# A change to a kernel

A Trainium2 kernel in Tile for eight cores. Each change is traced through the code before it is run; then its result is given, and at the end why.

## The inputs

From the reference program:

~~~python
kernel_name = 'mk_metaformer_d1_conv_nchw256_42d1e8'
~~~

The reference program's inputs, by name, type and shape, before any split over the cores:

~~~text
x: bfloat16 [4, 256, 64, 64]
L0_conv_wq: bfloat16 [64, 256]
L0_conv_bq: bfloat16 [64]
L0_conv_wk: bfloat16 [64, 256]
L0_conv_bk: bfloat16 [64]
L0_conv_wv: bfloat16 [256, 256]
L0_conv_bv: bfloat16 [256]
L0_ffn_attention_mask: bfloat16 [8, 1, 1, 4096]
L0_ffn_wr: bfloat16 [256, 1]
L0_ffn_br: bfloat16 [1]
L0_ffn_w1: bfloat16 [256, 1024]
L0_ffn_b1: bfloat16 [1024]
L0_ffn_w2: bfloat16 [1024, 256]
L0_ffn_b2: bfloat16 [256]
~~~

## The kernel

This version passes the check below. Lines that stand in the diff are not repeated here, as marked.

~~~python
from contextlib import ExitStack
import concourse.bass as bass
from concourse import mybir
from concourse.masks import make_identity
from concourse.libnrt import PhysicalAddress, get_dma_mask_from_physical, logical_to_physical_core_id
F32 = mybir.dt.float32
BF = mybir.dt.bfloat16
ALU = mybir.AluOpType
ACTF = mybir.ActivationFunctionType
AX = mybir.AxisListType
GROUPS = [list(range(8))]
NROUND = 6
KVW = 4 * 258 + 2 * 128
PE = mybir.EngineType.PE
DVE = mybir.EngineType.DVE
ACT = mybir.EngineType.Activation
POOL = mybir.EngineType.Pool
SP = mybir.EngineType.SP
def route(arm, rank):
    phys = logical_to_physical_core_id(arm.logical - arm.logical % 8 + rank, arm.node_id_4)
    pa = PhysicalAddress.from_phys(phys, node_id=arm.node_id_4)
    return dict(pid=pa.pnc, routing_id=pa.rid, dma_engine_mask=get_dma_mask_from_physical(int(arm) % 128, phys))
def arrivals(arm, senders):
    me = int(arm) % 128
    base = arm.logical - arm.logical % 8
    total = 0
    for r in senders:
        src = logical_to_physical_core_id(base + r, arm.node_id_4)
        total += bin(get_dma_mask_from_physical(src, me)).count("1")
    return total
def input_shard_spec():
# ... lines 32 to 38 stand in the diff
    wq, bq = ins["L0_conv_wq"], ins["L0_conv_bq"]
    wk = ins["L0_conv_wk"]
    wv, bv = ins["L0_conv_wv"], ins["L0_conv_bv"]
    wr, br = ins["L0_ffn_wr"], ins["L0_ffn_br"]
    w1, b1 = ins["L0_ffn_w1"], ins["L0_ffn_b1"]
    w2, b2 = ins["L0_ffn_w2"], ins["L0_ffn_b2"]
    pid_s = nc.sync.partition_id()
    pid_v = nc.vector.partition_id()
    half = pid_s % 2
    batch_v = pid_v // 2
    with ExitStack() as es:
        cp = es.enter_context(tc.sbuf_pool(name="const", bufs=1))
        wp = es.enter_context(tc.sbuf_pool(name="work", bufs=2))
        att = tc.sbuf_pool(name="att", bufs=1)
        at = att.__enter__()
        pre = tc.sbuf_pool(name="pre", bufs=1)
        pp = pre.__enter__()
        wvs = pp.tile([128, 2, 256], BF, name="wvs")
        nc.scalar.dma_start(out=wvs[:], in_=wv[:, :].rearrange("(t p) c -> p t c", p=128))
        wqk = pp.tile([128, 256], BF, name="wqk")
        nc.scalar.dma_start(out=wqk[0:64, :], in_=wk[:, :])
        nc.scalar.dma_start(out=wqk[64:128, :], in_=wq[:, :])
        xs = pp.tile([128, 2, 2048], BF, name="xs")
        for g in range(4):
            nc.sync.dma_start(
# ... lines 64 to 78 stand in the diff
        nc.sync.dma_start(out=w2s[:], in_=w2[:, :].rearrange("(t p) d -> p t d", p=128))
        b1s = cp.tile([128, 8], BF, name="b1s")
        nc.sync.dma_start(out=b1s[:], in_=b1[:].rearrange("(t p) -> p t", p=128), allow_slow_non_contiguous=True)
        b2s = cp.tile([128, 2], BF, name="b2s")
# ... lines 83 to 88 stand in the diff
        nc.gpsimd.memset(ones[:], 1.0)
        nhalf = cp.tile([128, 8], F32, name="nhalf")
        nc.gpsimd.memset(nhalf[:], -0.5)
        kvo = [at.tile([128, KVW], BF, name=f"kvo{g}") for g in range(4)]
        kvr = [at.tile([128, KVW], BF, name=f"kvr{g}") for g in range(4)]
        for g in range(4):
            nc.gpsimd.memset(kvo[g][:, 0:1032].rearrange("p (a b) -> p a b", b=258)[:, :, 256:258], 1.0)
        def v_of(mt):
            t = (kvo if mt < 16 else kvr)[(mt % 16) // 4]
            return t[:, (mt % 4) * 258 : (mt % 4) * 258 + 257]
        def k_of(pair):
            t = (kvo if pair < 8 else kvr)[(pair % 8) // 2]
            return t[:, 1032 + (pair % 2) * 128 : 1032 + (pair % 2) * 128 + 128]
        qT = cp.tile([128, 2048], BF, name="qT")
        xT = at.tile([128, 16, 256], F32, name="xT")
        uT = cp.tile([128, 2, 2048], BF, name="uT")
        baseT = cp.tile([128, 2, 2048], BF, name="baseT")
        uu = cp.tile([128, 16, 256], BF, name="uu")
# ... lines 107 to 237 stand in the diff
                for g in range(4):
# ... lines 239 to 275 stand in the diff
                (recv,) = cc.sems
# ... lines 277 to 307 stand in the diff
                nc.vector.tensor_scalar(
                    out=uu[:, ti, :], in0=tt[:, nt, :], scalar1=mv[:, nt, 0:1], scalar2=ve[:, nt : nt + 1],
# ... lines 310 to 355 stand in the diff
        alls = [ap_.tile([128, 2, 8, 512], BF, name=f"all{ch}") for ch in range(4)]
# ... lines 357 to 379 stand in the diff
                            py[dh][:], lhsT=w2s[:, ht, dh * 128 : (dh + 1) * 128], rhs=hT[:, ht, :],
                            start=(ht == 0), stop=(ht == 7),
                        )
                for ht in range(8):
                    ph = psf.tile([128, 512], F32, name="ph", bufs=2)
                    for h in range(2):
                        nc.tensor.matmul(
# ... lines 387 to 402 stand in the diff
                wq = cp.tile([128, NROUND, 32], F32, name="wq")
                nc.vector.tensor_scalar(
                    out=wq[:, 0, :].rearrange("p (a b) -> p a b", b=16), in0=every[:, bass.ds(batch_v * 2, 2), :],
                    scalar1=binv[:], scalar2=0.5, op0=ALU.mult, op1=ALU.add,
                )
                wn = cp.tile([128, 16], F32, name="wn")
                lo = lo0
                for r in range(NROUND):
                    cm = wp.tile([128, 15, 32], BF, name="cm")
                    nc.vector.scalar_tensor_tensor(
                        out=cm[:], in0=wq[:, r, :].unsqueeze(1).to_broadcast([128, 15, 32]), scalar=lo[:],
                        in1=grid[:].unsqueeze(2).to_broadcast([128, 15, 32]), op0=ALU.subtract, op1=ALU.is_gt,
                    )
                    cnt = wp.tile([128, 15], BF, name="cnt")
                    with nc.allow_low_precision(reason="counts up to 32 are exact"):
                        nc.vector.reduce_sum(cnt[:], cm[:], axis=AX.X)
                    yield
                    lo16 = wp.tile([128, 1], F32, name="lo16")
                    nc.vector.tensor_scalar(out=lo16[:], in0=lo[:], scalar1=16.0, scalar2=None, op0=ALU.mult)
                    if r + 1 < NROUND:
                        nc.vector.tensor_scalar(
                            out=wq[:, r + 1, :], in0=wq[:, r, :], scalar1=16.0, scalar2=None, op0=ALU.mult
                        )
                    else:
                        nc.vector.tensor_scalar(
                            out=wn[:], in0=wmine[:], scalar1=binv[:], scalar2=0.5, op0=ALU.mult, op1=ALU.add
                        )
# ... lines 430 to 436 stand in the diff
                    nc.vector.tensor_scalar(
                        out=ind[:], in0=pc[:], scalar1=2046.5, scalar2=lo16[:], op0=ALU.is_gt, op1=ALU.add, accum_out=lo2[:]
                    )
                    lo = lo2
# ... lines 441 to 460 stand in the diff
                        return
# ... lines 462 to 506 stand in the diff
~~~

## The check

Each version is built for the chip and then run in the instruction-level simulator with its race detector on. The run must end, and the outputs must be finite and agree with the reference within bounds. A version can fail by a data race, a semaphore race, a deadlock, NaN or inf, wrong values, a read of memory that it has not written, or a refusal by the build. The simulator fills memory that was never written with NaN and refuses most reads of bytes that still belong to an earlier tile. Tile gives a tile its slot at its first write; tiles of one tag take their slots in the order in which the code first writes them, while other ready work may be reordered; a deadlock over slots is found when the kernel is built. The race detector takes semaphore waits and drains, with what follows from them, as order. Queue order serves between TensorE's matmuls and transposes, except in the row-tile case below; on another engine it does not order a compute instruction's write after an earlier compute instruction's read, whatever the distance. It also counts as data races, when nothing orders them, two engines on one PSUM bank and 32-partition quadrant, reads included; two matmuls from different row tiles of one tiling mode into one bank and quadrant; and two Pool instructions in which different Q7 cores both read or both write the same 16 partitions, the cores being counted from each operand's start partition. A wait on an engine's compute instruction covers its earlier compute instructions. Most reads of SBUF or PSUM bytes last written under another tensor's name are refused, padding included.

## Change 1, to the kernel above

~~~diff
--- before.py
+++ after.py
@@ -32,7 +32,7 @@
     return {"x": (("core_a", "core_b"), None, None, None)}
 def kernel(tc, ins, outs):
     nc = tc.nc
-    with tc.manual_schedule(engines={PE}):
+    with tc.manual_schedule(engines={PE, DVE, ACT, POOL}):
         _kernel(tc, nc, ins, outs)
 def _kernel(tc, nc, ins, outs):
     x, out = ins["x"], outs[0]
@@ -64,15 +64,15 @@
                 out=xs[:, :, g * 512 : (g + 1) * 512].rearrange("p h (a b) -> p h a b", b=64),
                 in_=x[0].rearrange("(h p) a b -> p h a b", p=128)[:, :, bass.ds(half * 32 + g * 8, 8), :],
             )
+        bqd = cp.tile([128, 1], BF, name="bqd")
+        nc.sync.dma_start(out=bqd[0:64, :], in_=bq[:].unsqueeze(1))
+        nc.sync.dma_start(out=bqd[64:128, :], in_=bq[:].unsqueeze(1))
         bvb = cp.tile([128, 256], BF, name="bvb")
-        nc.scalar.dma_start(out=bvb[:], in_=bv[:].partition_broadcast(128))
-        bqd = cp.tile([128, 1], BF, name="bqd")
-        nc.scalar.dma_start(out=bqd[0:64, :], in_=bq[:].unsqueeze(1))
-        nc.scalar.dma_start(out=bqd[64:128, :], in_=bq[:].unsqueeze(1))
+        nc.sync.dma_start(out=bvb[:], in_=bv[:].partition_broadcast(128))
         wrb = cp.tile([128, 256], BF, name="wrb")
-        nc.scalar.dma_start(out=wrb[:], in_=wr[:, 0].partition_broadcast(128))
+        nc.sync.dma_start(out=wrb[:], in_=wr[:, 0].partition_broadcast(128))
         brb = cp.tile([128, 1], BF, name="brb")
-        nc.scalar.dma_start(out=brb[:], in_=br[:].partition_broadcast(128))
+        nc.sync.dma_start(out=brb[:], in_=br[:].partition_broadcast(128))
         w1s = cp.tile([128, 2, 1024], BF, name="w1s")
         nc.sync.dma_start(out=w1s[:], in_=w1[:, :].rearrange("(t p) h -> p t h", p=128))
         w2s = cp.tile([128, 8, 256], BF, name="w2s")
@@ -83,6 +83,8 @@
         nc.sync.dma_start(out=b2s[:], in_=b2[:].rearrange("(t p) -> p t", p=128), allow_slow_non_contiguous=True)
         warm = cp.tile([128, 512], BF, name="warm")
         nc.vector.memset(warm[:], 0.0)
+        warm2 = cp.tile([128, 1], BF, name="warm2")
+        nc.scalar.activation(out=warm2[:], in_=warm[:, 0:1], func=ACTF.Exp)
         ident = cp.tile([128, 128], BF, name="ident")
         make_identity(nc, ident[:])
         ones = cp.tile([128, 128], BF, name="ones")
@@ -107,131 +109,140 @@
         bb = cp.tile([128, 16, 256], BF, name="bb")
         wmine = cp.tile([128, 16], F32, name="wmine")
         yT = cp.tile([128, 2, 2048], BF, name="yT")
-        with (
-            tc.psum_pool(name="ps_a", bufs=1, reuse_waits="tile") as psa,
-            tc.manual_schedule(engines={PE, DVE, ACT, POOL}),
-        ):
-            for i in range(10):
-                pw = psa.tile([128, 512], F32, name="pw", tag="tr", bufs=2)
-                nc.tensor.matmul(pw[:], lhsT=warm[:, 0:128], rhs=warm[:], start=True, stop=True)
-            wb = cp.tile([128, 2, 384], BF, name="wb")
-            x2 = pp.tile([128, 2, 2048], BF, name="x2")
-            rstd = pp.tile([128, 16], F32, name="rstd")
-            pst = psa.tile([128, 16, 2], F32, name="pst")
-            def square(g):
-                sl = slice(g * 512, (g + 1) * 512)
-                nc.vector.tensor_tensor(out=x2[:, 0, sl], in0=xs[:, 0, sl], in1=xs[:, 0, sl], op=ALU.mult)
-                nc.scalar.activation(out=x2[:, 1, sl], in_=xs[:, 1, sl], func=ACTF.Square)
-            def sums(g):
-                for j in range(4 * g, 4 * g + 4):
-                    sj = slice(j * 128, (j + 1) * 128)
-                    for k, src in enumerate([xs, x2]):
-                        for h in range(2):
-                            nc.tensor.matmul(
-                                pst[:, j, k : k + 1], lhsT=src[:, h, sj], rhs=ones[:, 0:1],
-                                start=(j == 0 and k == 0 and h == 0), stop=(k == 1 and h == 1), skip_group_check=True,
-                            )
-            def scales(g2):
-                sl = slice(g2 * 8, g2 * 8 + 8)
-                t1 = wp.tile([128, 8], F32, name="t1")
-                nc.vector.tensor_scalar(out=t1[:], in0=pst[:, sl, 0], scalar1=1.0 / 256, scalar2=None, op0=ALU.mult)
-                nc.vector.tensor_tensor(out=t1[:], in0=t1[:], in1=t1[:], op=ALU.mult)
-                t2 = wp.tile([128, 8], F32, name="t2")
-                nc.vector.scalar_tensor_tensor(
-                    out=t2[:], in0=pst[:, sl, 1], scalar=1.0 / 256, in1=t1[:], op0=ALU.mult, op1=ALU.subtract
-                )
-                nc.vector.tensor_scalar(out=t2[:], in0=t2[:], scalar1=0.0, scalar2=1e-6, op0=ALU.max, op1=ALU.add)
-                nc.gpsimd.tensor_tensor(out=rstd[:, sl], in0=t2[:], in1=nhalf[:], op=ALU.pow)
-            rs = cp.tile([128, 3], F32, name="rs")
-            wc = pp.tile([128, 3, 256], BF, name="wc")
-            wsrc = [wvs[:, 0, :], wvs[:, 1, :], wqk[:]]
-            for i, src in enumerate(wsrc):
-                nc.vector.reduce_sum(rs[:, i : i + 1], src, axis=AX.X)
-            nc.vector.tensor_scalar(out=rs[:], in0=rs[:], scalar1=1.0 / 256, scalar2=None, op0=ALU.mult)
-            for i, src in enumerate(wsrc):
-                nc.vector.tensor_scalar(out=wc[:, i, :], in0=src, scalar1=rs[:, i : i + 1], scalar2=None, op0=ALU.subtract)
-            square(0)
-            for h in range(2):
-                pt = psa.tile([128, 384], BF, name="pt", tag="tr", bufs=2)
-                for i in range(3):
-                    nc.tensor.transpose(pt[:, i * 128 : (i + 1) * 128], wc[:, i, h * 128 : (h + 1) * 128], ident[:])
-                nc.vector.tensor_copy(out=wb[:, h, :], in_=pt[:])
-            def residual(g):
-                px = psa.tile([128, 1024], BF, name="px")
-                for j in range(4):
-                    for h in range(2):
-                        nc.tensor.transpose(
-                            px[:, (j * 2 + h) * 128 : (j * 2 + h + 1) * 128],
-                            xs[:, h, (g * 4 + j) * 128 : (g * 4 + j + 1) * 128], ident[:],
-                        )
-                nc.vector.tensor_tensor(
-                    out=xT[:, 4 * g : 4 * g + 4, :],
-                    in0=px[:].rearrange("p (a b) -> p a b", b=256),
-                    in1=bvb[:].unsqueeze(1).to_broadcast([128, 4, 256]),
-                    op=ALU.add,
-                )
-            def project(pr):
-                ps = psa.tile([128, 2, 512], F32, name="psx", bufs=2)
-                for j in range(2):
-                    sl = slice((pr * 2 + j) * 128, (pr * 2 + j + 1) * 128)
+        bank = es.enter_context(ExitStack())
+        low = bank.enter_context(tc.psum_pool(name="ps_low", bufs=1, reuse_waits="tile"))
+        upper = tc.psum_pool(name="ps_x", bufs=1, reuse_waits="tile")
+        psx = upper.__enter__()
+        turns = [0]
+        def bank_tile(shape, dt, name, at=None):
+            if at is None:
+                at = turns[0] % 3
+                turns[0] += 1
+            return low.tile(shape, dt, name=name, tag=f"b{at}")
+        for i in range(9):
+            pw = bank_tile([128, 512], F32, "pw")
+            nc.tensor.matmul(pw[:], lhsT=warm[:, 0:128], rhs=warm[:], start=True, stop=True)
+        wb = cp.tile([128, 2, 384], BF, name="wb")
+        x2 = pp.tile([128, 2, 2048], BF, name="x2")
+        rstd = pp.tile([128, 16], F32, name="rstd")
+        pst = bank_tile([128, 16, 2], F32, "pst", at=3)
+        def square(g):
+            sl = slice(g * 512, (g + 1) * 512)
+            nc.vector.tensor_tensor(out=x2[:, 0, sl], in0=xs[:, 0, sl], in1=xs[:, 0, sl], op=ALU.mult)
+            nc.scalar.activation(out=x2[:, 1, sl], in_=xs[:, 1, sl], func=ACTF.Square)
+        def sums(g):
+            for j in range(4 * g, 4 * g + 4):
+                sj = slice(j * 128, (j + 1) * 128)
+                for k, src in enumerate([xs, x2]):
                     for h in range(2):
                         nc.tensor.matmul(
-                            ps[:, j, 0:384], lhsT=xs[:, h, sl], rhs=wb[:, h, :], start=(h == 0), stop=(h == 1)
-                        )
-                return pr, ps
-            def evict(pr, ps):
-                r2 = rstd[:, pr * 2 : pr * 2 + 2]
-                kk = wp.tile([128, 2, 64], BF, name="kk")
-                nc.vector.tensor_tensor(
-                    out=kk[:], in0=ps[:, :, 256:320], in1=r2.unsqueeze(2).to_broadcast([128, 2, 64]), op=ALU.mult
-                )
-                qq = wp.tile([128, 2, 2, 64], BF, name="qq")
-                nc.vector.tensor_tensor(
-                    out=qq[:], in0=ps[:, :, 320:384].unsqueeze(2).to_broadcast([128, 2, 2, 64]),
-                    in1=r2.unsqueeze(2).unsqueeze(3).to_broadcast([128, 2, 2, 64]), op=ALU.mult,
-                )
+                            pst[:, j, k : k + 1], lhsT=src[:, h, sj], rhs=ones[:, 0:1],
+                            start=(j == 0 and k == 0 and h == 0), stop=(k == 1 and h == 1), skip_group_check=True,
+                        )
+        def scales(g):
+            sl = slice(g * 4, g * 4 + 4)
+            t0 = wp.tile([128, 4], F32, name="t0")
+            nc.vector.tensor_copy(out=t0[:], in_=pst[:, sl, 0])
+            t1 = wp.tile([128, 4], F32, name="t1")
+            nc.vector.tensor_tensor(out=t1[:], in0=t0[:], in1=t0[:], op=ALU.mult)
+            t2 = wp.tile([128, 4], F32, name="t2")
+            nc.vector.scalar_tensor_tensor(
+                out=t2[:], in0=pst[:, sl, 1], scalar=256.0, in1=t1[:], op0=ALU.mult, op1=ALU.subtract
+            )
+            nc.vector.tensor_scalar(out=t2[:], in0=t2[:], scalar1=0.0, scalar2=65536e-6, op0=ALU.max, op1=ALU.add)
+            nc.gpsimd.tensor_tensor(out=rstd[:, sl], in0=t2[:], in1=nhalf[:, 0:4], op=ALU.pow)
+        rs = cp.tile([128, 3], F32, name="rs")
+        wc = pp.tile([128, 3, 256], BF, name="wc")
+        wsrc = [wvs[:, 0, :], wvs[:, 1, :], wqk[:]]
+        for i, src in enumerate(wsrc):
+            nc.vector.reduce_sum(rs[:, i : i + 1], src, axis=AX.X)
+        nc.vector.tensor_scalar(out=rs[:], in0=rs[:], scalar1=1.0 / 256, scalar2=None, op0=ALU.mult)
+        for i, src in enumerate(wsrc):
+            nc.vector.tensor_scalar(
+                out=wc[:, i, :], in0=src, scalar1=rs[:, i : i + 1], scalar2=256.0, op0=ALU.subtract, op1=ALU.mult
+            )
+        square(0)
+        for h in range(2):
+            pt = bank_tile([128, 384], BF, "pt")
+            for i in range(3):
+                nc.tensor.transpose(pt[:, i * 128 : (i + 1) * 128], wc[:, i, h * 128 : (h + 1) * 128], ident[:])
+            nc.vector.tensor_copy(out=wb[:, h, :], in_=pt[:])
+        def residual(g):
+            px = bank_tile([128, 1024], BF, "px", at=g)
+            for j in range(4):
+                for h in range(2):
+                    nc.tensor.transpose(
+                        px[:, (j * 2 + h) * 128 : (j * 2 + h + 1) * 128],
+                        xs[:, h, (g * 4 + j) * 128 : (g * 4 + j + 1) * 128], ident[:],
+                    )
+            nc.vector.tensor_tensor(
+                out=xT[:, 4 * g : 4 * g + 4, :],
+                in0=px[:].rearrange("p (a b) -> p a b", b=256),
+                in1=bvb[:].unsqueeze(1).to_broadcast([128, 4, 256]),
+                op=ALU.add,
+            )
+        def project(pr):
+            ps = psx.tile([128, 2, 512], F32, name="psx", bufs=2)
+            for j in range(2):
+                sl = slice((pr * 2 + j) * 128, (pr * 2 + j + 1) * 128)
+                for h in range(2):
+                    nc.tensor.matmul(
+                        ps[:, j, 0:384], lhsT=xs[:, h, sl], rhs=wb[:, h, :], start=(h == 0), stop=(h == 1)
+                    )
+            return pr, ps
+        def evict(pr, ps):
+            r2 = rstd[:, pr * 2 : pr * 2 + 2]
+            kk = wp.tile([128, 2, 64], BF, name="kk", bufs=6)
+            nc.vector.tensor_tensor(
+                out=kk[:], in0=ps[:, :, 256:320], in1=r2.unsqueeze(2).to_broadcast([128, 2, 64]), op=ALU.mult
+            )
+            qq = wp.tile([128, 2, 2, 64], BF, name="qq", bufs=6)
+            nc.vector.tensor_tensor(
+                out=qq[:], in0=ps[:, :, 320:384].unsqueeze(2).to_broadcast([128, 2, 2, 64]),
+                in1=r2.unsqueeze(2).unsqueeze(3).to_broadcast([128, 2, 2, 64]), op=ALU.mult,
+            )
+            for j in range(2):
+                mt = pr * 2 + j
+                nc.scalar.activation(
+                    out=v_of(mt)[:, 0:256], in_=ps[:, j, 0:256], func=ACTF.Copy, scale=rstd[:, mt : mt + 1]
+                )
+            return kk, qq
+        def turn(g, kqs):
+            pk = bank_tile([128, 768], BF, "pk")
+            for i, (kk, qq) in enumerate(kqs):
+                nc.tensor.transpose(pk[:, i * 128 : (i + 1) * 128], kk[:].rearrange("p a b -> p (a b)"), ident[:])
                 for j in range(2):
-                    mt = pr * 2 + j
-                    nc.scalar.activation(
-                        out=v_of(mt)[:, 0:256], in_=ps[:, j, 0:256], func=ACTF.Copy, scale=rstd[:, mt : mt + 1]
-                    )
-                return kk, qq
-            def turn(g, kqs):
-                pk = psa.tile([128, 768], BF, name="pk", tag="tr", bufs=2)
-                for i, (kk, qq) in enumerate(kqs):
-                    nc.tensor.transpose(pk[:, i * 128 : (i + 1) * 128], kk[:].rearrange("p a b -> p (a b)"), ident[:])
-                    for j in range(2):
-                        nc.tensor.transpose(
-                            pk[:, 256 + (i * 2 + j) * 128 : 256 + (i * 2 + j + 1) * 128],
-                            qq[:, j].rearrange("p a b -> p (a b)"), ident[:],
-                        )
-                nc.vector.tensor_copy(out=kvo[g][:, 1032:1288], in_=pk[:, 0:256])
-                nc.scalar.activation(
-                    out=qT[:, g * 512 : (g + 1) * 512], in_=pk[:, 256:768], func=ACTF.Identity, bias=bqf[:], scale=1.0
-                )
-            sums(0)
-            square(1)
-            sums(1)
-            square(2)
-            square(3)
-            scales(0)
-            a = project(0)
-            b = project(1)
-            sums(2)
-            sums(3)
-            scales(1)
-            kqs = [evict(*a), evict(*b)]
-            bqf = cp.tile([128, 1], F32, name="bqf")
-            nc.vector.tensor_copy(out=bqf[:], in_=bqd[:])
-            for g in range(1, 4):
-                a = project(2 * g)
-                b = project(2 * g + 1)
-                turn(g - 1, kqs)
-                residual(g - 1)
-                kqs = [evict(*a), evict(*b)]
-            turn(3, kqs)
-            residual(3)
-        pre.__exit__(None, None, None)
+                    nc.tensor.transpose(
+                        pk[:, 256 + (i * 2 + j) * 128 : 256 + (i * 2 + j + 1) * 128],
+                        qq[:, j].rearrange("p a b -> p (a b)"), ident[:],
+                    )
+            nc.vector.tensor_copy(out=kvo[g][:, 1032:1288], in_=pk[:, 0:256])
+            nc.scalar.activation(
+                out=qT[:, g * 512 : (g + 1) * 512], in_=pk[:, 256:768], func=ACTF.Identity, bias=bqd[:], scale=1.0
+            )
+        sums(0)
+        scales(0)
+        pend = [project(0)]
+        square(1)
+        sums(1)
+        scales(1)
+        pend.append(project(1))
+        kqs = []
+        for p in range(2, 8):
+            kqs.append(evict(*pend.pop(0)))
+            if p < 4:
+                square(p)
+                sums(p)
+                scales(p)
+            pend.append(project(p))
+            if p >= 4 and p % 2 == 0:
+                turn(p // 2 - 2, kqs[:2])
+                kqs = kqs[2:]
+        for _ in range(2):
+            kqs.append(evict(*pend.pop(0)))
+        turn(2, kqs[:2])
+        turn(3, kqs[2:])
+        upper.__exit__(None, None, None)
         with tc.collective(replica_groups=GROUPS, shared_outs=[t[:] for t in kvr], sems=4, stream="kv") as cc:
             for arm in tc.SwitchCoreId([POOL], n=128):
                 rank = arm.logical % 8
@@ -239,37 +250,39 @@
                     cc.remote_dma(kvr[g][:], kvo[g][:], remote_sem=cc.sems[g], **route(arm, rank ^ 1))
                 for g in range(4):
                     cc.wait_inc(cc.sems[g], arrivals(arm, [rank ^ 1]), acquire=[kvr[g][:]])
+        def later_constants():
+            nc.gpsimd.iota(
+                jj[:], pattern=[[1, 15]], base=1, channel_multiplier=0, allow_small_or_imprecise_dtypes=True
+            )
+            nc.vector.tensor_copy(out=brf[:], in_=brb[:])
+            wsum = cp.tile([128, 1], F32, name="wsum")
+            nc.vector.reduce_sum(wsum[:], wrb[:], axis=AX.X)
+            nc.vector.tensor_scalar(out=wsum[:], in0=wsum[:], scalar1=1.0 / 256, scalar2=None, op0=ALU.mult)
+            nc.vector.tensor_scalar(out=wrc[:], in0=wrb[:], scalar1=wsum[:], scalar2=None, op0=ALU.subtract)
+            bnd = cp.tile([128, 1], F32, name="bnd")
+            nc.vector.tensor_tensor_reduce(
+                out=junk[:], in0=wrc[:], in1=wrc[:], scale=256.0, scalar=1e-30, op0=ALU.mult, op1=ALU.add,
+                accum_out=bnd[:],
+            )
+            nc.gpsimd.tensor_tensor(out=bnd[:], in0=bnd[:], in1=nhalf[:, 0:1], op=ALU.pow)
+            nc.vector.reciprocal(out=bnd[:], in_=bnd[:])
+            babs = cp.tile([128, 1], F32, name="babs")
+            nc.vector.tensor_scalar(out=babs[:], in0=brf[:], scalar1=-1.0, scalar2=None, op0=ALU.mult)
+            nc.vector.tensor_tensor(out=babs[:], in0=babs[:], in1=brf[:], op=ALU.max)
+            nc.vector.scalar_tensor_tensor(
+                out=bnd[:], in0=bnd[:], scalar=1.01, in1=babs[:], op0=ALU.mult, op1=ALU.add
+            )
+            nc.vector.reciprocal(out=binv[:], in_=bnd[:])
+            nc.vector.tensor_scalar(out=binv[:], in0=binv[:], scalar1=1.0 / 2.02, scalar2=None, op0=ALU.mult)
+            nc.vector.tensor_scalar(out=grid[:], in0=jj[:], scalar1=1.0 / 16, scalar2=None, op0=ALU.mult)
+            nc.vector.memset(lo0[:], 0.0)
         jj = cp.tile([128, 15], F32, name="jj")
-        nc.gpsimd.iota(jj[:], pattern=[[1, 15]], base=1, channel_multiplier=0, allow_small_or_imprecise_dtypes=True)
+        grid = cp.tile([128, 15], F32, name="grid")
         brf = cp.tile([128, 1], F32, name="brf")
-        nc.vector.tensor_copy(out=brf[:], in_=brb[:])
-        b1f = cp.tile([128, 8], F32, name="b1f")
-        nc.vector.tensor_copy(out=b1f[:], in_=b1s[:])
-        b2f = cp.tile([128, 2], F32, name="b2f")
-        nc.vector.tensor_copy(out=b2f[:], in_=b2s[:])
-        wsum = cp.tile([128, 1], F32, name="wsum")
-        nc.vector.reduce_sum(wsum[:], wrb[:], axis=AX.X)
-        nc.vector.tensor_scalar(out=wsum[:], in0=wsum[:], scalar1=1.0 / 256, scalar2=None, op0=ALU.mult)
         wrc = cp.tile([128, 256], F32, name="wrc")
-        nc.vector.tensor_scalar(out=wrc[:], in0=wrb[:], scalar1=wsum[:], scalar2=None, op0=ALU.subtract)
-        bnd = cp.tile([128, 1], F32, name="bnd")
         junk = cp.tile([128, 256], F32, name="junk")
-        nc.vector.tensor_tensor_reduce(
-            out=junk[:], in0=wrc[:], in1=wrc[:], scale=256.0, scalar=1e-30, op0=ALU.mult, op1=ALU.add, accum_out=bnd[:]
-        )
-        nc.gpsimd.tensor_tensor(out=bnd[:], in0=bnd[:], in1=nhalf[:, 0:1], op=ALU.pow)
-        nc.vector.reciprocal(out=bnd[:], in_=bnd[:])
-        babs = cp.tile([128, 1], F32, name="babs")
-        nc.vector.tensor_scalar(out=babs[:], in0=brf[:], scalar1=-1.0, scalar2=None, op0=ALU.mult)
-        nc.vector.tensor_tensor(out=babs[:], in0=babs[:], in1=brf[:], op=ALU.max)
-        nc.vector.scalar_tensor_tensor(out=bnd[:], in0=bnd[:], scalar=1.01, in1=babs[:], op0=ALU.mult, op1=ALU.add)
         binv = cp.tile([128, 1], F32, name="binv")
-        nc.vector.reciprocal(out=binv[:], in_=bnd[:])
-        nc.vector.tensor_scalar(out=binv[:], in0=binv[:], scalar1=1.0 / 2.02, scalar2=None, op0=ALU.mult)
-        grid = cp.tile([128, 15], F32, name="grid")
-        nc.vector.tensor_scalar(out=grid[:], in0=jj[:], scalar1=1.0 / 16, scalar2=None, op0=ALU.mult)
         lo0 = cp.tile([128, 1], F32, name="lo0")
-        nc.vector.memset(lo0[:], 0.0)
         every = cp.tile([128, 8, 16], F32, name="every")
         def exchange():
             with tc.collective(replica_groups=GROUPS, shared_outs=[every[:]], sems=1) as cc:
@@ -277,31 +290,43 @@
                 n = cc.remote_dma_broadcast_einops(every[:], wmine[:], remote_sem=recv, repeat="R p f -> S p R f")
                 cc.wait_inc(recv, n, acquire=[every[:]])
         def post(ch, acc):
+            last = ch == 3
             lr = wp.tile([128, 4], F32, name="lr")
             tt = at.tile([128, 4, 256], F32, name="tt", bufs=2)
             mv = wp.tile([128, 4, 2], F32, name="mv")
             dot = wp.tile([128, 4], F32, name="dot")
             pj = wp.tile([128, 4, 256], F32, name="pj", bufs=1)
+            ve = wp.tile([128, 4], F32, name="ve")
+            sl = slice(ch * 4, ch * 4 + 4)
+            def moments(nt):
+                bs = wp.tile([128, nc.vector.BN_STATS_DIM], F32, name="bs")
+                nc.vector.bn_stats(out=bs[:], in_=tt[:, nt, :])
+                nc.vector.bn_aggr(out=mv[:, nt, :], in_=bs[:])
+            def scale(a, b):
+                nc.vector.tensor_scalar(out=ve[:, a:b], in0=mv[:, a:b, 1], scalar1=1e-5, scalar2=None, op0=ALU.add)
+                nc.gpsimd.tensor_tensor(out=ve[:, a:b], in0=ve[:, a:b], in1=nhalf[:, a:b], op=ALU.pow)
             for nt in range(4):
                 nc.vector.reciprocal(out=lr[:, nt : nt + 1], in_=acc[nt][:, 256:257])
                 nc.vector.scalar_tensor_tensor(
                     out=tt[:, nt, :], in0=acc[nt][:, 0:256], scalar=lr[:, nt : nt + 1], in1=xT[:, ch * 4 + nt, :],
                     op0=ALU.mult, op1=ALU.add,
                 )
-            for nt in range(4):
-                nc.gpsimd.tensor_tensor(out=pj[:, nt, :], in0=tt[:, nt, :], in1=wrc[:], op=ALU.mult)
-            for nt in range(4):
-                bs = wp.tile([128, nc.vector.BN_STATS_DIM], F32, name="bs")
-                nc.vector.bn_stats(out=bs[:], in_=tt[:, nt, :])
-                nc.vector.bn_aggr(out=mv[:, nt, :], in_=bs[:])
-            ve = wp.tile([128, 4], F32, name="ve")
-            nc.vector.tensor_scalar(out=ve[:], in0=mv[:, :, 1], scalar1=1e-5, scalar2=None, op0=ALU.add)
-            nc.gpsimd.tensor_tensor(out=ve[:], in0=ve[:], in1=nhalf[:, 0:4], op=ALU.pow)
+                if last:
+                    nc.gpsimd.tensor_tensor(out=pj[:, nt, :], in0=tt[:, nt, :], in1=wrc[:], op=ALU.mult)
+                    moments(nt)
+                    if nt == 2:
+                        scale(0, 3)
+            if last:
+                scale(3, 4)
+            else:
+                for nt in range(4):
+                    nc.gpsimd.tensor_tensor(out=pj[:, nt, :], in0=tt[:, nt, :], in1=wrc[:], op=ALU.mult)
+                    moments(nt)
+                scale(0, 4)
             nc.vector.reduce_sum(dot[:], pj[:], axis=AX.X)
-            sl = slice(ch * 4, ch * 4 + 4)
             nc.vector.tensor_tensor(out=dot[:], in0=dot[:], in1=ve[:], op=ALU.mult)
             nc.vector.tensor_scalar(out=wmine[:, sl], in0=dot[:], scalar1=brf[:], scalar2=None, op0=ALU.add)
-            if ch == 3:
+            if last:
                 exchange()
             for nt in range(4):
                 ti = ch * 4 + nt
@@ -310,46 +335,52 @@
                     op0=ALU.subtract, op1=ALU.mult,
                 )
             nc.gpsimd.tensor_tensor(out=bb[:, sl, :], in0=uu[:, sl, :], in1=tt[:], op=ALU.add)
-        accpool = tc.psum_pool(name="ps_acc", bufs=1, reuse_waits="tile")
-        psc = accpool.__enter__()
-        with tc.psum_pool(name="ps_s", bufs=1, reuse_waits="tile") as pss:
-            acc = None
-            pend = None
-            def av(p):
-                ch, b, pt = p
-                nonlocal acc
-                if b == 0:
-                    acc = [psc.tile([128, 512], F32, name=f"acc{i}") for i in range(4)]
-                for j in range(4):
-                    mt = b * 4 + j
-                    for nt in range(4):
-                        nc.tensor.matmul(
-                            acc[nt][:, 0:257], lhsT=pt[:, j, nt * 128 : (nt + 1) * 128], rhs=v_of(mt),
-                            start=(mt == 0), stop=(mt == 31),
-                        )
-                if b == 7:
-                    with tc.manual_schedule(engines={PE, DVE, POOL}):
-                        post(ch, acc)
-            for ch in range(4):
-                for b in range(8):
-                    s = pss.tile([128, 4, 512], F32, name="s")
-                    qs = slice(ch * 512, (ch + 1) * 512)
-                    for pr in range(2):
-                        for u in range(2):
-                            nc.tensor.matmul(
-                                s[:, pr * 2 + u, :], lhsT=k_of(b * 2 + pr)[u * 64 : u * 64 + 64, :],
-                                rhs=qT[u * 64 : u * 64 + 64, qs], start=True, stop=True,
-                            )
-                    pt = wp.tile([128, 4, 512], BF, name="pexp", bufs=3)
-                    for pr in range(2):
-                        nc.scalar.activation(
-                            out=pt[:, pr * 2 : pr * 2 + 2, :], in_=s[:, pr * 2 : pr * 2 + 2, :], func=ACTF.Exp
-                        )
-                    if pend is not None:
-                        av(pend)
-                    pend = (ch, b, pt)
-            av(pend)
-        accpool.__exit__(None, None, None)
+        upper = tc.psum_pool(name="ps_s", bufs=1, reuse_waits="tile")
+        pss = upper.__enter__()
+        acc = None
+        def scores(ch, b):
+            s = pss.tile([128, 4, 512], F32, name="s")
+            qs = slice(ch * 512, (ch + 1) * 512)
+            for pr in range(2):
+                for u in range(2):
+                    nc.tensor.matmul(
+                        s[:, pr * 2 + u, :], lhsT=k_of(b * 2 + pr)[u * 64 : u * 64 + 64, :],
+                        rhs=qT[u * 64 : u * 64 + 64, qs], start=True, stop=True,
+                    )
+            pt = wp.tile([128, 4, 512], BF, name="pexp", bufs=3)
+            for pr in range(2):
+                nc.scalar.activation(
+                    out=pt[:, pr * 2 : pr * 2 + 2, :], in_=s[:, pr * 2 : pr * 2 + 2, :], func=ACTF.Exp
+                )
+            return ch, b, pt
+        def av(ch, b, pt):
+            nonlocal acc
+            if b == 0:
+                acc = [bank_tile([128, 512], F32, f"acc{i}", at=i) for i in range(4)]
+            order = [(j, nt) for j in range(4) for nt in range(4)]
+            if b in (0, 7):
+                order.sort(key=lambda o: o[1])
+            for j, nt in order:
+                mt = b * 4 + j
+                nc.tensor.matmul(
+                    acc[nt][:, 0:257], lhsT=pt[:, j, nt * 128 : (nt + 1) * 128], rhs=v_of(mt),
+                    start=(mt == 0), stop=(mt == 31),
+                )
+        todo = [(ch, b) for ch in range(4) for b in range(8)]
+        pend = scores(0, 0)
+        for g in range(4):
+            residual(g)
+        later_constants()
+        pre.__exit__(None, None, None)
+        for nxt in todo[1:] + [None]:
+            new = scores(*nxt) if nxt else None
+            if nxt is None:
+                upper.__exit__(None, None, None)
+            av(*pend)
+            if pend[1] == 7:
+                post(pend[0], acc)
+            pend = new
+        bank.close()
         att.__exit__(None, None, None)
         ap_ = es.enter_context(tc.sbuf_pool(name="gat", bufs=1))
         outv = out.rearrange("b (h p) y x -> b p h (y x)", p=128)
@@ -357,23 +388,24 @@
         mw = cp.tile([128, 16], BF, name="mw")
         gw = cp.tile([128, 2048], BF, name="gw")
         with (
-            tc.psum_pool(name="ps_g", bufs=1, reuse_waits="tile") as psg,
             tc.psum_pool(name="ps_f", bufs=1, reuse_waits="tile") as psf,
-            tc.manual_schedule(engines={PE, DVE}),
         ):
+            def flip(ch, src, dst, eng):
+                cs = slice(ch * 512, (ch + 1) * 512)
+                pu = psf.tile([128, 2, 512], BF, name="pu", bufs=2)
+                for nt in range(4):
+                    for h in range(2):
+                        nc.tensor.transpose(
+                            pu[:, h, nt * 128 : (nt + 1) * 128], src[:, ch * 4 + nt, h * 128 : (h + 1) * 128], ident[:]
+                        )
+                if eng is nc.scalar:
+                    nc.scalar.copy(out=dst[:, :, cs], in_=pu[:])
+                else:
+                    nc.vector.tensor_copy(out=dst[:, :, cs], in_=pu[:])
             def ffn(ch):
                 cs = slice(ch * 512, (ch + 1) * 512)
-                for src, dst in ((uu, uT), (bb, baseT)):
-                    pu = psf.tile([128, 2, 512], BF, name="pu", bufs=2)
-                    for nt in range(4):
-                        for h in range(2):
-                            nc.tensor.transpose(
-                                pu[:, h, nt * 128 : (nt + 1) * 128], src[:, ch * 4 + nt, h * 128 : (h + 1) * 128], ident[:]
-                            )
-                    nc.vector.tensor_copy(out=dst[:, :, cs], in_=pu[:])
-                yield
                 hT = wp.tile([128, 8, 512], BF, name="hT")
-                py = [psg.tile([128, 512], F32, name=f"py{dh}") for dh in range(2)]
+                py = [psf.tile([128, 512], F32, name=f"py{dh}") for dh in range(2)]
                 def back(ht):
                     for dh in range(2):
                         nc.tensor.matmul(
@@ -387,16 +419,20 @@
                             ph[:], lhsT=w1s[:, h, ht * 128 : (ht + 1) * 128], rhs=uT[:, h, cs], start=(h == 0), stop=(h == 1)
                         )
                     nc.scalar.activation(
-                        out=hT[:, ht, :], in_=ph[:], func=ACTF.Gelu_apprx_tanh, bias=b1f[:, ht : ht + 1], scale=1.0
-                    )
+                        out=hT[:, ht, :], in_=ph[:], func=ACTF.Gelu_apprx_tanh, bias=b1s[:, ht : ht + 1], scale=1.0
+                    )
+                    if ht == 4 and ch < 3:
+                        flip(ch + 1, uu, uT, nc.scalar)
                     if ht > 1:
                         back(ht - 2)
                     yield
+                if ch < 3:
+                    flip(ch + 1, bb, baseT, nc.vector)
                 back(6)
                 back(7)
                 for dh in range(2):
-                    nc.vector.tensor_scalar(
-                        out=yT[:, dh, cs], in0=py[dh][:], scalar1=b2f[:, dh : dh + 1], scalar2=None, op0=ALU.add
+                    nc.scalar.activation(
+                        out=yT[:, dh, cs], in_=py[dh][:], func=ACTF.Identity, bias=b2s[:, dh : dh + 1], scale=1.0
                     )
                 yield
             def threshold():
@@ -430,7 +466,7 @@
                         nc.vector.tensor_scalar(
                             out=wn[:], in0=wn[:], scalar1=16.0**NROUND, scalar2=None, op0=ALU.mult
                         )
-                    pc = psg.tile([128, 15], F32, name="pc")
+                    pc = psf.tile([128, 15], F32, name="pc")
                     nc.tensor.matmul(pc[:], lhsT=ones[:], rhs=cnt[:], start=True, stop=True)
                     ind = wp.tile([128, 15], F32, name="ind")
                     lo2 = wp.tile([128, 1], F32, name="lo2")
@@ -441,20 +477,19 @@
                 nc.vector.scalar_tensor_tensor(
                     out=mw[:], in0=wn[:], scalar=lo[:], in1=wmine[:], op0=ALU.is_gt, op1=ALU.mult
                 )
-            def gate(ch):
-                pg = psg.tile([128, 512], F32, name="pg")
+            def gated(ch):
+                cs = slice(ch * 512, (ch + 1) * 512)
+                pg = psf.tile([128, 512], F32, name="pg")
                 for nt in range(4):
                     ti = ch * 4 + nt
                     nc.tensor.matmul(
                         pg[:, nt * 128 : (nt + 1) * 128], lhsT=mw[:, ti : ti + 1].to_broadcast([128, 128]), rhs=ident[:],
                         start=True, stop=True,
                     )
-                nc.vector.tensor_copy(out=gw[:, ch * 512 : (ch + 1) * 512], in_=pg[:])
-            def zed(ch, dh):
-                cs = slice(ch * 512, (ch + 1) * 512)
-                z = alls[ch][:, dh, 0, :]
-                nc.vector.tensor_tensor(out=z, in0=yT[:, dh, cs], in1=gw[:, cs], op=ALU.mult)
-                nc.vector.tensor_tensor(out=z, in0=z, in1=baseT[:, dh, cs], op=ALU.add)
+                for dh in range(2):
+                    z = alls[ch][:, dh, 0, :]
+                    nc.vector.tensor_tensor(out=z, in0=yT[:, dh, cs], in1=pg[:], op=ALU.mult)
+                    nc.vector.tensor_tensor(out=z, in0=z, in1=baseT[:, dh, cs], op=ALU.add)
             def run(gen, n=99):
                 for _ in range(n):
                     if next(gen, 0) == 0:
@@ -462,45 +497,60 @@
             with tc.collective(
                 replica_groups=GROUPS, shared_outs=[a[:] for a in alls], sems=8
             ) as cc:
-                def ship(ch, dh):
+                seen = []
+                def ship(pieces):
                     for arm in tc.SwitchCoreId([POOL, SP], n=128):
                         rank = arm.logical % 8
-                        sem = cc.sems[ch * 2 + dh]
                         if rank:
-                            cc.remote_dma(alls[ch][:, dh, rank, :], alls[ch][:, dh, 0, :], remote_sem=sem, **route(arm, 0))
+                            for ch, dh in pieces:
+                                cc.remote_dma(
+                                    alls[ch][:, dh, rank, :], alls[ch][:, dh, 0, :], remote_sem=cc.sems[ch * 2 + dh],
+                                    **route(arm, 0),
+                                )
                             continue
-                        if ch == 0 and dh == 0:
+                        if not seen:
                             cc.wait_entry_barrier(synchronizes=[a[:] for a in alls])
-                        cc.wait_inc(sem, arrivals(arm, range(1, 8)), acquire=[alls[ch][:, dh, 1:8, :]])
-                        for b in range(4):
-                            nc.sync.dma_start(
-                                out=outv[b, :, dh, :].rearrange("p (a n) -> p a n", a=2)[:, :, ch * 512 : (ch + 1) * 512],
-                                in_=alls[ch][:, dh, 2 * b : 2 * b + 2, :],
+                        for ch, dh in pieces:
+                            ts = slice(ch * 512, (ch + 1) * 512)
+                            nc.sync.dma_start(out=outv[0, :, dh, ts], in_=alls[ch][:, dh, 0, :])
+                        for ch, dh in pieces:
+                            t1 = slice(2048 + ch * 512, 2048 + (ch + 1) * 512)
+                            ts = slice(ch * 512, (ch + 1) * 512)
+                            cc.wait_inc(
+                                cc.sems[ch * 2 + dh], arrivals(arm, range(1, 8)), acquire=[alls[ch][:, dh, 1:8, :]]
                             )
+                            nc.sync.dma_start(out=outv[0, :, dh, t1], in_=alls[ch][:, dh, 1, :])
+                            for b in range(1, 4):
+                                nc.sync.dma_start(
+                                    out=outv[b, :, dh, :].rearrange("p (a n) -> p a n", a=2)[:, :, ts],
+                                    in_=alls[ch][:, dh, 2 * b : 2 * b + 2, :],
+                                )
+                    seen.append(1)
+                flip(0, uu, uT, nc.scalar)
+                flip(0, bb, baseT, nc.vector)
                 th = threshold()
-                run(ffn(0))
+                f = ffn(0)
+                run(f, 6)
+                run(th, 1)
+                run(f, 2)
+                run(th, 1)
+                run(f)
                 f = ffn(1)
-                for _ in range(NROUND):
+                for _ in range(NROUND - 2):
                     run(f, 2)
                     run(th, 1)
                 run(f)
                 f = ffn(2)
-                run(f, 3)
+                run(f, 1)
                 run(th)
-                for c in range(2):
-                    gate(c)
-                    for dh in range(2):
-                        zed(c, dh)
-                        ship(c, dh)
+                gated(0)
+                gated(1)
+                ship([(0, 0), (0, 1), (1, 0), (1, 1)])
                 run(f)
                 f = ffn(3)
-                run(f, 1)
-                gate(2)
-                for dh in range(2):
-                    zed(2, dh)
-                    ship(2, dh)
-                gate(3)
+                run(f, 2)
+                gated(2)
+                ship([(2, 0), (2, 1)])
                 run(f)
-                for dh in range(2):
-                    zed(3, dh)
-                    ship(3, dh)
+                gated(3)
+                ship([(3, 0), (3, 1)])
~~~

### Trace

1. Inventory, in diff order.
- `manual_schedule` covers PE, DVE, ACT and POOL for the whole kernel.
- The bias loads move from the ACT queue to SP.
- `warm2` is added.
- The front end gets pools `ps_low` (tags b0 to b3) and `ps_x`, with `wc` scaled by 256 and `scales` per group of four.
- `later_constants` becomes a deferred function; `b1f`, `b2f` and `bqf` disappear.
- `post` is reordered for ch 3.
- Attention uses `ps_s` plus `bank_tile(..., at=i)`.
- The FFN stage has one pool `ps_f`, with `flip` split out.
- `gated` replaces `gate`/`zed`, and `ship` takes lists of pieces.

2. PSUM space. `psx` is `[128, 2, 512]` F32, two banks, `bufs=2`: 4 banks. b0 to b3 take one bank each, so the sum is 8. Next, `s` takes 4 banks beside the 4 low ones. In `ps_f`: pu 2, py0, py1, ph 2, pc, pg, which is 8. All fit.

3. Tags of `ps_low`, in first-write order. Nine `pw` use turns 0 to 8, `pt` uses turns 9 and 10 (b0, b1), and `turn` uses 11 to 14 (b2, b0, b1, b2). `pst` holds b3 until `scales(3)`. Residuals take b0 to b3, then `acc0..3` the same four. Does any tile wait for a reader that comes later in program order? `scales(3)` runs at p=3, long before `residual(3)`; each `px` is read by its own `tensor_tensor` before the first `av`. No cycle arises.

4. The `psx` rotation. Before the loop, `pend` holds projects 0 and 1, both slots. At p=2 the loop calls `evict(*pend.pop(0))` before `project(2)`; p=4 evicts 2 before project 4; p=7 evicts 5 before project 7. Every slot is freed by earlier DVE and ACT instructions. `kqs` is at most four long at the end (4, 5, 6, 7), and `kk` and `qq` have `bufs=6`.

5. Does `rstd` exist in time? `evict(0)` reads columns 0:2 from `scales(0)`; `evict(2)` at p=4 reads 4:6 from `scales(1)`; `evict(7)` reads 14:16 from `scales(3)`, issued at p=3. All are written earlier.

6. Arithmetic. `t0` is the sum S, and t2 = 256·Q − S² is 65536·var. Adding `65536e-6` matches 1e-6, so `pow` −0.5 gives rstd/256. The weights are `(src - rs) * 256`, so K, Q and V keep their scale; a power of two costs BF16 nothing. `scalar_tensor_tensor` has one PSUM input (`pst`) and SBUF `t1`, which obeys the one-PSUM-input rule.

7. `pst` accumulation. Only j=0, k=0, h=0 has `start`; the bits of the bank are cleared once, and later columns overwrite and then add. Do the DVE reads of `scales(g)` now interleave badly with `sums(g+1)`? The Trainium skill's PSUM page says that VectorE accesses do not change the bits and that a synchronised mid-group read is allowed. Both go through one tile, whose same-bank accesses from two engines are serialised. The same serialisation keeps the DVE and ACT reads of `ps` and `pk` apart.

8. Biases in BF16. `bias=bqd[:]`, `b1s`, `b2s` replace F32 copies. The skill's activation-table page says bias may be a per-partition SBUF pointer; it does not state that pointer's dtype for ScalarE. No printed line or page forbids BF16. All three are DMA-written before use. This remains a small open risk for the build.

9. Moved reads of `pre`. `residual` reads `xs` after `scores(0, 0)`; `pre.__exit__` stands after those calls and after `later_constants`, so no later reader of `xs`, `x2` or `rstd` exists. The exit now happens with PSUM pools open; SBUF order (att, then pre) is still nested, and PSUM order (low, then upper) too.

10. KV collective on Pool. Pool issues four sends, then four waits, then `iota` and the `bnd` pow. DVE stalls on `bnd` until the partner's KV arrives. Could this loop? The partner's sends need `turn(3)` of that core, ahead of its own waits, so both proceed. `jj`, `brf`, `wrc`, `junk`, `binv`, `grid` and `lo0` are all bound before the call and written before `post` or `threshold` reads them.

11. Attention. `new = scores(*nxt)` is issued, then `av(*pend)`. `s` has one slot; its two `exp` calls precede the next scores. For b=0, sorting by nt keeps j ascending, so mt=0 is first in each bank; for b=7, mt=31 is last per nt. Post of ch reads `acc` before `av(ch+1, 0)` rewrites those banks. On the last trip `upper` closes before the final `av`, which writes only the low pool. Three `pexp` slots cover the two live ones.

12. `post` for ch=3: `scale(0, 3)` after nt=2 and `scale(3, 4)` after the loop cover `ve` 0:4. `mv` columns come from `moments` beforehand. `pj` is fully written before `reduce_sum`. `exchange` blocks Pool before `bb` of ch 3, but wmine is already complete on every core independently.

13. FFN order. `ffn` now yields 8 + 1 times. ffn(0): 6, th, 2, th, rest; ffn(1): four pairs with th, rest. That is six `th` steps for six rounds, then `run(th)` finishes `mw` before `gated(0)`. `flip(0)` precedes ffn(0); `flip(1, uu)` occurs at ht=4 of ffn(0), and bb at its end; ffn(2) does group 3. `baseT` and `yT` are therefore written before gated(0), (1), (2), (3). Does PE, held by `pc`, starve DVE? `pc` needs `cnt`, already issued on DVE, and `cnt` needs `every`, whose exchange needs no FFN work. That closes it.

14. `gated`: `in0=yT` in SBUF and `in1=pg[:]` in PSUM is one PSUM input. `gw` has lost both writer and reader, so no unwritten byte is read.

15. `ship`. Non-zero ranks send each piece to its own semaphore `ch * 2 + dh`, eight in all. Rank 0 waits for the entry barrier while `seen` is empty, and `seen` grows only after every arm. Slice 0 is stored from local data; slice 1 goes to `2048 + ch * 512`, and b 1 to 3 cover slices 2 to 7 after the wait. All output is stored once.

16. Space. `kk` grows by 4 × 256 B and `qq` by 4 × 512 B; growth is small.

17. Weighing. No ordering, slot or arithmetic fault follows. The riskiest new access is the late `xs` read with b3 passing from `pst` to `px` to `acc3`; it is closed by `pre.__exit__` after `residual(g)` and by `scales(3)` at p=3. The BF16 bias is the remaining doubt. A pass is expected.

Verdict before the run: it passes the check (chance of passing: 75 in 100).

### Result

The version passed the check.

## Why change 1 passed

A near version deadlocked:

~~~text
concourse.bass_interp.DeadlockException: Deadlock detected!
Tile psx_361 (needed by I-362, InstMatmult from kernel.py::189) is waiting for a slot of tag 'psx' (without tag= or offset=, a tile's tag is its name) of pool 'ps_x' (bufs=2); all of that tag's slots are held by psx_313, psx_350.
Tile kk_355 (needed by I-356, InstTensorTensor from kernel.py::196) is waiting for a slot of tag 'kk' (without tag= or offset=, a tile's tag is its name) of pool 'work' (bufs=2); all of that tag's slots are held by kk_281, kk_318.
If the tiles on a line above must be live at the same time, raise bufs= for their tag or give some of them another tag.
[cut]
~~~

From that version to this one:

~~~diff
--- before.py
+++ after.py
@@ -193,9 +193,9 @@
         def evict(pr, ps):
             r2 = rstd[:, pr * 2 : pr * 2 + 2]
-            kk = wp.tile([128, 2, 64], BF, name="kk")
+            kk = wp.tile([128, 2, 64], BF, name="kk", bufs=6)
             nc.vector.tensor_tensor(
                 out=kk[:], in0=ps[:, :, 256:320], in1=r2.unsqueeze(2).to_broadcast([128, 2, 64]), op=ALU.mult
             )
-            qq = wp.tile([128, 2, 2, 64], BF, name="qq")
+            qq = wp.tile([128, 2, 2, 64], BF, name="qq", bufs=6)
             nc.vector.tensor_tensor(
                 out=qq[:], in0=ps[:, :, 320:384].unsqueeze(2).to_broadcast([128, 2, 2, 64]),
~~~

The easiest place to break is the front-end pipeline. At p=4 the loop runs `kqs.append(evict(*pend.pop(0)))` for pair 2 while `kk` and `qq` of pairs 0 and 1 still wait for `turn(p // 2 - 2, kqs[:2])`. That turn comes after `pend.append(project(p))` in the same trip, and PE keeps code order under `manual_schedule`.

With the default two slots of pool `work`, as in the near version, the third `kk` finds none. `evict(2)` then cannot release its `psx`, `project(4)` cannot get one, and `turn(0)`, which would free `kk`, is queued on PE behind `project(4)`.

The message fits: `psx_361` waits while `psx_313` and `psx_350` hold both slots, and `kk_355` waits while `kk_281` and `kk_318` hold both. By the loop order these are likely projects 4, 2 and 3, and evicts 2, 0 and 1.

`bufs=6` on `kk` and `qq` breaks the ring. Counted in code order, at most four of each are live (pairs 4 to 7, before `turn(2, kqs[:2])`). The rule is from the message: a tile waits until a slot of its tag is free. Tile found the near version's cycle at build.

The trace in hindsight. The forecast was right. Step 4 decided it: evict comes before project, `kqs` reaches four, and `bufs=6` covers that. It did not ask what two slots would do at p=4, and step 16 treated the count only as space (its 4 × 256 B and 4 × 512 B are correct).

Step 10 is false in "DVE stalls on `bnd` until the partner's KV arrives": `cc.wait_inc` here only declares a count and holds no engine; later accesses to `kvr` wait for it. Step 12's "`exchange` blocks Pool before `bb` of ch 3" is wrong if the block is put on its `cc.wait_inc(recv, n, acquire=[every[:]])`, which holds no engine either: later accesses to `every` wait for the count.

Step 17 called the `xs` read with the b3 handover the riskiest; the near version's run points to the `kk` ring.

The pass settles step 8's doubt for the build and simulator: BF16 bias pointers are accepted. On a chip that is not run.

To carry over. When a software pipeline puts a project between an evict and the turn that reads the evicted tiles, count in code order how many evicted tiles are live before that turn, and compare with `bufs` for each tag, following the PE queue for a ring.
